# A per-partition sum-of-squares statistic added to the scalar engine's prologue, stored to DRAM and reloaded as a broadcast row

A Trainium2 kernel in raw Bass, reviewed for correctness before it was run.

## The reference

~~~python
import numpy as np
import jax
import jax.numpy as jnp
def _softmax(x, axis=-1):
    return jax.nn.softmax(x, axis=axis)
def _gelu(x):
    return jax.nn.gelu(x, approximate=True)
def _silu(x):
    return jax.nn.silu(x)
def _sigmoid(x):
    return jax.nn.sigmoid(x)
def _layernorm(x, axis=-1, eps=1e-05):
    m = jnp.mean(x, axis=axis, keepdims=True)
    v = jnp.var(x, axis=axis, keepdims=True)
    return (x - m) / jnp.sqrt(v + eps)
def _scatter_add(tgt, idx, src, axis=0):
    return tgt.at[idx].add(src)
def _segment_sum(src, seg, n):
    return jax.ops.segment_sum(src, seg, n)
kernel_name = 'mk_metaformer_d1_conv_nchw128_r2_fd9990'
def setup_inputs(seed: int=0):
    np.random.seed(seed)
    _w = jnp.asarray
    def _rec_inputs():
        import jax
        import jax.numpy as jnp
        _gk = jax.random.key(seed)
        x = -0.0001142 + 0.9999 * jax.random.normal(jax.random.fold_in(_gk, 1), (16, 64, 36, 100), jnp.float32)
        return x
    x = _rec_inputs()
    def _L0_conv_setup():
        import jax, jax.numpy as jnp
        import numpy as np
        B, C, H, W = (16, 64, 36, 100)
        K, PAD = (9, 4)
        def conv1d(x, w):
            return jax.lax.conv_general_dilated(x, w, window_strides=(1,), padding=[(PAD, PAD)], dimension_numbers=('NCH', 'OIH', 'NCH'))
        def sweep_fwd(seq, w):
            def step(carry, row):
                new = row + jax.nn.relu(conv1d(carry, w))
                return (new, new)
            _, out = jax.lax.scan(step, seq[0], seq[1:])
            return jnp.concatenate([seq[:1], out], axis=0)
        def sweep_bwd(seq, w):
            rev = seq[::-1]
            def step(carry, row):
                new = row + jax.nn.relu(conv1d(carry, w))
                return (new, new)
            _, out = jax.lax.scan(step, rev[0], rev[1:-1])
            return jnp.concatenate([seq[:1], out[::-1], seq[-1:]], axis=0)
        key = jax.random.key(seed)
        kx, kd, ku, kr, kl = jax.random.split(key, 5)
        s = 0.03
        return {'x': jax.random.normal(kx, (B, C, H, W), jnp.float32), 'w_d': jax.random.normal(kd, (C, C, 1, K), jnp.float32) * s, 'w_u': jax.random.normal(ku, (C, C, 1, K), jnp.float32) * s, 'w_r': jax.random.normal(kr, (C, C, K, 1), jnp.float32) * s, 'w_l': jax.random.normal(kl, (C, C, K, 1), jnp.float32) * s}
    _L0_conv_all = _L0_conv_setup()
    _L0_conv_in = {k: v for k, v in _L0_conv_all.items() if k in ('w_d', 'w_u', 'w_r', 'w_l')}
    del _L0_conv_all
    def _L0_ffn_setup():
        import jax, jax.numpy as jnp
        import numpy as np
        B, N, D, C, E, K = (8, 4096, 64, 64, 8, 2)
        key = jax.random.key(seed)
        k0, k1, k2 = jax.random.split(key, 3)
        x = jax.random.normal(k0, (B, N, D), dtype=jnp.float32)
        router_w = jax.random.normal(k1, (D, E), dtype=jnp.float32) * 0.05
        router_b = jnp.zeros((E,), dtype=jnp.float32)
        expert_w = jax.random.normal(k2, (E, D, C), dtype=jnp.float32) * (1.0 / np.sqrt(D))
        expert_b = jnp.zeros((E, C), dtype=jnp.float32)
        return {'x': x, 'router_w': router_w, 'router_b': router_b, 'expert_w': expert_w, 'expert_b': expert_b}
    _L0_ffn_all = _L0_ffn_setup()
    _L0_ffn_in = {k: v for k, v in _L0_ffn_all.items() if k in ('router_w', 'router_b', 'expert_w', 'expert_b')}
    del _L0_ffn_all
    return {'x': x, 'L0_conv_w_d': _L0_conv_in['w_d'], 'L0_conv_w_u': _L0_conv_in['w_u'], 'L0_conv_w_r': _L0_conv_in['w_r'], 'L0_conv_w_l': _L0_conv_in['w_l'], 'L0_ffn_router_w': _L0_ffn_in['router_w'], 'L0_ffn_router_b': _L0_ffn_in['router_b'], 'L0_ffn_expert_w': _L0_ffn_in['expert_w'], 'L0_ffn_expert_b': _L0_ffn_in['expert_b']}
def reference(x, L0_conv_w_d, L0_conv_w_u, L0_conv_w_r, L0_conv_w_l, L0_ffn_router_w, L0_ffn_router_b, L0_ffn_expert_w, L0_ffn_expert_b):
    import jax
    import jax.numpy as jnp
    def _L0_conv_ref(x, w_d, w_u, w_r, w_l):
        import jax, jax.numpy as jnp
        import numpy as np
        B, C, H, W = (16, 64, 36, 100)
        K, PAD = (9, 4)
        def conv1d(x, w):
            return jax.lax.conv_general_dilated(x, w, window_strides=(1,), padding=[(PAD, PAD)], dimension_numbers=('NCH', 'OIH', 'NCH'))
        def sweep_fwd(seq, w):
            def step(carry, row):
                new = row + jax.nn.relu(conv1d(carry, w))
                return (new, new)
            _, out = jax.lax.scan(step, seq[0], seq[1:])
            return jnp.concatenate([seq[:1], out], axis=0)
        def sweep_bwd(seq, w):
            rev = seq[::-1]
            def step(carry, row):
                new = row + jax.nn.relu(conv1d(carry, w))
                return (new, new)
            _, out = jax.lax.scan(step, rev[0], rev[1:-1])
            return jnp.concatenate([seq[:1], out[::-1], seq[-1:]], axis=0)
        wd = w_d[:, :, 0, :]
        wu = w_u[:, :, 0, :]
        wr = w_r[:, :, :, 0]
        wl = w_l[:, :, :, 0]
        rows = jnp.transpose(x, (2, 0, 1, 3))
        rows = sweep_fwd(rows, wd)
        rows = sweep_bwd(rows, wu)
        x = jnp.transpose(rows, (1, 2, 0, 3))
        cols = jnp.transpose(x, (3, 0, 1, 2))
        cols = sweep_fwd(cols, wr)
        cols = sweep_bwd(cols, wl)
        return jnp.transpose(cols, (1, 2, 3, 0))
    def _L0_ffn_ref(x, router_w, router_b, expert_w, expert_b):
        import jax, jax.numpy as jnp
        import numpy as np
        B, N, D, C, E, K = (8, 4096, 64, 64, 8, 2)
        router_probs = jax.nn.softmax(x @ router_w + router_b, axis=-1)
        top_p, top_i = jax.lax.top_k(router_probs, K)
        top_p = top_p / jnp.sum(top_p, axis=-1, keepdims=True)
        expert_out = jnp.einsum('bnd,edc->bnec', x, expert_w) + expert_b
        gathered = jnp.take_along_axis(expert_out, top_i[..., None], axis=2)
        return jnp.einsum('bnk,bnkc->bnc', top_p, gathered)
    def _gn(v, G=32, eps=1e-05):
        B_, C_, H_, W_ = v.shape
        g = v.reshape(B_, G, C_ // G, H_, W_)
        m = jnp.mean(g, axis=(2, 3, 4), keepdims=True)
        s = jnp.var(g, axis=(2, 3, 4), keepdims=True)
        return ((g - m) / jnp.sqrt(s + eps)).reshape(v.shape)
    def _ln_c(v, eps=1e-06):
        m = jnp.mean(v, axis=1, keepdims=True)
        s = jnp.var(v, axis=1, keepdims=True)
        return (v - m) / jnp.sqrt(s + eps)
    def _ln_t(v, eps=1e-05):
        m = jnp.mean(v, axis=-1, keepdims=True)
        s = jnp.var(v, axis=-1, keepdims=True)
        return (v - m) / jnp.sqrt(s + eps)
    def _to_tokens(v):
        B_, C_, H_, W_ = v.shape
        return v.reshape(B_, C_, H_ * W_).transpose(0, 2, 1)
    def _from_tokens(t, like):
        B_, C_, H_, W_ = like.shape
        return t.transpose(0, 2, 1).reshape(B_, C_, H_, W_)
    x = x + _L0_conv_ref(_ln_c(x), L0_conv_w_d, L0_conv_w_u, L0_conv_w_r, L0_conv_w_l)
    t = _to_tokens(x)
    t = t + _L0_ffn_ref(_ln_t(t), L0_ffn_router_w, L0_ffn_router_b, L0_ffn_expert_w, L0_ffn_expert_b)
    x = _from_tokens(t, x)
    return x
_drawn_inputs = setup_inputs
def setup_inputs(seed=0):
    import zlib
    import numpy as np
    out = dict(_drawn_inputs(seed))
    spreads = {'L0_ffn_router_b': (0.0, 0.1), 'L0_ffn_expert_b': (0.0, 0.368)}
    factors = {}
    for name, (base, spread) in spreads.items():
        noise = np.random.default_rng([zlib.crc32(name.encode()), seed]).standard_normal(out[name].shape)
        drawn = base * np.exp(spread * noise) if base else spread * noise
        out[name] = jnp.asarray(drawn.astype(out[name].dtype))
    for name, factor in factors.items():
        out[name] = (out[name] * factor).astype(out[name].dtype)
    return out
~~~

## The kernel before

This version passed the check below.

Parts that the change does not touch are left out, as marked.

~~~python
from contextlib import ExitStack
import concourse.bass as bass
from concourse import mybir
F32 = mybir.dt.float32
F32R = mybir.dt.float32r
ALU = mybir.AluOpType
ACT = mybir.ActivationFunctionType
AX = mybir.AxisListType
def metaformer_kernel(nc, x, x_col, w_d, w_u, w_r, w_l, router_w, router_b, expert_w, expert_b, out):
    HP, P, G, W, BG = out.shape
    B, C, H = G * BG, P // 2, 2 * HP
    E = expert_w.shape[0]
    WP = W // 2
    SH = w_d.shape[1]
    SHIFTS = [0, -1, 1, -2, 2]
    REG = B * W
    NV, NH = BG * WP, HP * BG
    CH = 4
    NC = REG // CH
    TN = 128
    TILES = -(-REG // TN)
    TAIL = REG - (TILES - 1) * TN
    NG = TILES * 2
    TC = 3
    NCK = -(-TILES // TC)
    TOKS = TILES * TN
    CLW = P + 2 * E
    BIG = 1.0e30
    ctx = ExitStack()
    with ctx:
        def sb(name, shape, dt=F32):
            return ctx.enter_context(nc.sbuf_tensor(name, shape, dt))
        def sem(name):
            return ctx.enter_context(nc.semaphore(name))
        act_buf = sb("act_buf", [P, HP * REG])
        rows = act_buf[:, :].rearrange("p (h g n) -> p h g n", h=H, g=G)
        cols = act_buf[:, :].rearrange("p (j g w b) -> p j g w b", j=HP, g=G, w=W)
        x_in = sb("x_in", [P, 2, CH, NC])
        COLS = 5
        NBLK = W // COLS
        x_blk = x_in[:, :, :, :].rearrange("p s c n -> p s (c n)")[:, :, 0:COLS * REG * HP // W].rearrange(
            "p s (i g j b) -> p s i g j b", i=COLS, g=G, j=HP)
        parts = sb("parts", [P, 2 * 2 * TOKS], F32R)
        nwv = SH * P
        vw = parts[:, 0:4 * nwv].rearrange("p (k l s m) -> p k l s m", k=2, l=2, s=SH)
        carry = parts[:, 4 * nwv:4 * nwv + 2 * G * NV].rearrange("p (l g n) -> p l g n", l=2, g=G)
        tok = parts[:, :].rearrange("p (s l n) -> p s l n", s=2, l=2)
        NSM = NG * E
        scratch = sb("scratch", [P, 2 * E * P + 6 * NSM])
        raw_w = scratch[:, 0:2 * nwv].rearrange("p (k s m) -> p k s m", k=2, s=SH)
        new_row = scratch[:, 0:2 * 2 * G * NV].rearrange("p (a q g n) -> p a q g n", a=2, q=2, g=G)
        sm = scratch[:, 2 * E * P:].rearrange("p (k n e) -> p k n e", k=6, e=E)
        logit, hit, first = (sm[:, k] for k in range(3))
        gate = [sm[:, 3], sm[:, 4]]
        raw_logit = sm[:, 5]
        xt = x_in[:, :, :, :].rearrange("p s c n -> p (s c n)")
        tl = xt[:, 0:NCK * TC * CLW].rearrange("p (b t n) -> p b t n", b=NCK, t=TC)
        sqt = xt[:, NCK * TC * CLW:TC * (NCK * CLW + 2 * P)].rearrange("p (b t n) -> p b t n", b=2, t=TC)
        stat = sb("stat", [P, 3, 2, 2 * TC])
        late = sb("late", [P, SH * 2 * P])
        hw = late[:, 0:2 * nwv].rearrange("p (k s m) -> p k s m", k=2, s=SH)
        more = sb("more", [P, E * P])
        x_parts = sb("x_parts", [P, 2, 2, NC], F32R)
        sq_parts = parts[:, 2 * 2 * TOKS - 2 * 2 * NC:].rearrange("p (b l n) -> p b l n", b=2, l=2)
        early = act_buf[:, (HP - 8) * REG:(HP - 8) * REG + 3 * 4 * NC].rearrange("p (k b n) -> p k b n", k=3, b=4)
        kbuf = sb("kbuf", [P, G, HP, BG])
        spare = sb("spare", [P, 3 * 2 * NC])
        sq, lnv, rstd = (spare[:, 2 * NC * k:2 * NC * (k + 1)].rearrange("p (b n) -> p b n", b=2) for k in range(3))
        gated = [scratch[:, 0:E * P], scratch[:, E * P:2 * E * P], late[:, 0:E * P], more[:, :],
                 spare[:, 0:E * P], spare[:, E * P:2 * E * P]]
        gated = [g.rearrange("p (e m) -> p e m", e=E) for g in gated]
        ident = sb("ident", [P, P])
        mean_w = sb("mean_w", [P, P])
        cl_w = sb("cl_w", [P, CLW])
        center_w = cl_w[:, 0:P]
        mean_r = sb("mean_r", [P, P], F32R)
        center_r = sb("center_r", [P, P], F32R)
        eps_c = sb("eps_c", [P, 3])
        rank_w = sb("rank_w", [P, NG, E])
        ew = sb("ew", [P, E * C + E])
        eb = sb("eb", [P, E * C + E])
        em = sb("em", [P, 2, E * C], F32R)
        best = sb("best", [P, 3, NG])
        twin = [ctx.enter_context(nc.psum_tensor(f"twin{i}", [P, 2, 512], F32)) for i in range(4)]
        banks = [twin[i // 2][:, i % 2] for i in range(8)]
        CONV = [0, 1]
        CEN, VAR = [2, 3], [4, 5]
        CEN0, VAR0 = [2, 3, 6, 7], [4, 5]
        FRONT = CH + 2
        SUMS, LOG, CTB = [4, 5], 6, 7
        PREP = [6, 7]
        FILL_CT, FILL_TB = [7, 0, 1, 2, 3], [4, 5, 7, 4, 5]
        ACT_TILES = (9, 11, 12)
        COPY_TILES = (0, 6, 7, 8, 10)
        TERMS = [(0, 0), (0, 1), (1, 0)]
        LAG = 3
        SEQ = 2 * TILES
        QUAD = 4
        GROUPS = -(-TILES // QUAD)
        def act_gates(j, p):
            tiles = ACT_TILES + COPY_TILES
            return len(tiles) * j + sum(a <= p for a in tiles)
        bias_row = banks[LOG][:, 2 * NSM + 3 * NG:2 * NSM + 3 * NG + E]
        def stage_of(k):
            k = k % SEQ
            return k if k < 6 else (k - 6) % 5
        def stage(slot, p):
            return gated[stage_of(TILES * slot + p)]
        def stage_age(slot, p):
            k = TILES * slot + p
            return next(d for d in range(1, SEQ + 1) if stage_of(k - d) == stage_of(k))
        def tiles_of(c):
            return range(TC * c, min(TC * (c + 1), TILES))
        def later(n):
            return not isinstance(n, int) or n > 0
        NCST = 4 + E + 3 + 1
        SMN = 17
        GAP_STEP = 8
        EX_STEP = 12
        TURN_AT = [(0, 0), (1, 1), (2, 1), (3, 1), (4, 1)]
        COPY_AT = [(0, 0), (1, 0), (2, 1), (3, 1), (4, 1)]
        VAR_AT = [(0, 0), (2, 0), (3, 0), (3, 2), (4, 2)]
        INV_AT = [(2, 1), (3, 1), (4, 0), (5, 1), (6, 0)]
        SCALE_AT = [(2, 0), (3, 0), (4, 0), (4, 0), (4, 0)]
        BACK_AT = [(5, 1), (7, 0), (7, 1), (9, 0), (11, 0)]
        HIGH_AT = [(6, 0), (6, 1), (8, 0), (8, 1), (10, 1)]
        LOW_AT = [(5, 2), (7, 0), (7, 2), (9, 0), (11, 0)]
        STEP_AT = [(6, 2), (7, 1), (7, 1), (8, 0), (8, 0), (8, 1), (9, 0), (10, 0), (10, 2), (11, 0), (11, 0), (11, 1), (11, 1), (12, 0), (12, 1), (12, 1), (12, 2)]
        EXP_AT = (10, 1)
        def at(table, p, place):
            return [c for c, when in enumerate(table) if when == (p, place)]
        s_wd = sem("s_wd")
        s_wu = sem("s_wu")
        s_wcol = sem("s_wcol")
        s_eraw = sem("s_eraw")
        s_x = [[sem(f"s_x{slot}{g}") for g in range(G)] for slot in range(2)]
        s_id0 = sem("s_id0")
        s_id = sem("s_id")
        s_cst = sem("s_cst")
        s_wh = sem("s_wh")
        s_wv = sem("s_wv")
        s_cmean = sem("s_cmean")
        s_em = sem("s_em")
        s_cr = sem("s_cr")
        s_row0 = sem("s_row0")
        s_xp = sem("s_xp")
        s_sqa = sem("s_sqa")
        s_sqb = sem("s_sqb")
        s_d = sem("s_d")
        s_sq = sem("s_sq")
        s_v = sem("s_v")
        s_ln = sem("s_ln")
        s_r = sem("s_r")
        s_xn = sem("s_xn")
        s_h = [sem(f"s_h{g}") for g in range(G)]
        s_l = [sem(f"s_l{g}") for g in range(G)]
        s_mm = [sem(f"s_mm{g}") for g in range(G)]
        s_new = [sem(f"s_new{g}") for g in range(G)]
        s_trv = sem("s_trv")
        s_tra = sem("s_tra")
        s_k = [sem(f"s_k{g}") for g in range(G)]
        s_hm = [sem(f"s_hm{g}") for g in range(G)]
        s_xc = [sem("s_xc0"), sem("s_xc1")]
        s_cb = [sem(f"s_cb{g}") for g in range(G)]
        s_ct = sem("s_ct")
        s_sq2 = sem("s_sq2")
        s_cp = sem("s_cp")
        s_vr = sem("s_vr")
        s_ln2 = sem("s_ln2")
        s_r2 = sem("s_r2")
        s_xn2 = sem("s_xn2")
        s_tb = sem("s_tb")
        s_th = sem("s_th")
        s_tl = sem("s_tl")
        s_sm = sem("s_sm")
        s_ex = sem("s_ex")
        s_p = sem("s_p")
        s_g = sem("s_g")
        s_ga = sem("s_ga")
        s_ps = sem("s_ps")
        s_y = sem("s_y")
        s_o = sem("s_o")
        s_out = sem("s_out")
        block = ctx.enter_context(nc.Block())
        def halves(slot):
            return x_in[:, slot].rearrange("p (g a) n -> p g (a n)", g=G)
        @block.sync
        def _(sp):
            def load(j, slot):
                for g in range(G):
                    sp.dma_start(halves(slot)[:, g], x[j, :, g]).then_inc(s_x[slot][g], 16)
            load(0, 0)
            load(1, 1)
            sp.dma_start(raw_w[:, 1], w_u).then_inc(s_wu, 16)
            sp.dma_start(hw[:, 0], w_r).then_inc(s_wcol, 16)
            sp.dma_start(hw[:, 1], w_l).then_inc(s_wcol, 16)
            for q in range(2):
                half = slice(q * C, (q + 1) * C)
                sp.dma_start(ew[half, 0:E * C].rearrange("p (e c) -> p e c", e=E),
                              expert_w.rearrange("e d c -> d e c")).then_inc(s_eraw, 16)
                sp.dma_start(ew[half, E * C:], router_w).then_inc(s_eraw, 16)
            sp.dma_start(eb[:, 0:E * C],
                          expert_b.rearrange("(o e) c -> o (e c)", o=1).broadcast_to([P, E * C])).then_inc(s_eraw, 16)
            sp.dma_start(eb[:, E * C:], router_b.rearrange("(o e) -> o e", o=1).broadcast_to([P, E])).then_inc(s_eraw, 16)
            with sp.Fori(1, HP // 2) as i:
                for slot in range(2):
                    sp.wait_ge(s_d, 2 * CH * i - CH + CH * slot)
                    load(2 * i + slot, slot)
            def load_columns(k, slot):
                sp.dma_start(x_in[:, slot].rearrange("p c n -> p (c n)")[:, 0:COLS * REG * HP // W], x_col[k]).then_inc(s_xc[slot], 16)
            for slot in range(2):
                sp.wait_ge(s_d, CH * (HP - 1 + slot))
                load_columns(slot, slot)
            with sp.Fori(1, NBLK // 2) as i:
                for slot in range(2):
                    for g in range(G):
                        sp.wait_ge(s_cb[g], W + 2 * COLS * (i - 1) + COLS * (slot + 1) - 1)
                    load_columns(2 * i + slot, slot)
            def store(j):
                sp.wait_ge(s_o, 2 + GROUPS * (j + 1))
                for g in range(G):
                    sp.dma_start(out[j, :, g], cols[:, j, g]).then_inc(s_out, 16)
            with sp.Fori(0, HP) as j:
                store(j)
            sp.wait_ge(s_out, HP * 32)
        @block.gpsimd
        def _(pool):
            nc.gpsimd.memset(ident[:, :], 0.0).then_inc(s_id0, 1)
            pool.wait_ge(s_id0, 1)
            nc.gpsimd.affine_select(out=ident[:, :], in_=ident[:, :], compare_op=ALU.not_equal, fill=1.0,
                                    base=0, pattern=[[-1, P]], channel_multiplier=1).then_inc(s_id, 1)
            zero = eps_c[:, 2:3]
            def split_x(slot, c, n, b):
                m = n - FRONT
                src = x_in[:, slot, c]
                pool.wait_ge(s_d, n - 1)
                nc.gpsimd.tensor_tensor(x_parts[:, b, 0], src, zero.to_broadcast([P, NC]), ALU.add).then_inc(s_xp, 1)
                pool.wait_ge(s_xp, 2 * m + 1)
                nc.gpsimd.tensor_tensor(x_parts[:, b, 1], src, x_parts[:, b, 0].bitcast(F32), ALU.subtract).then_inc(s_xp, 1)
            pool.wait_ge(s_cst, NCST)
            for c in range(FRONT - CH, CH):
                pool.wait_ge(s_x[1][c // 2], 16)
                split_x(1, c, CH + c, c % 2)
            with pool.Fori(1, HP // 2) as i:
                for slot in range(2):
                    for c in range(CH):
                        pool.wait_ge(s_x[slot][c // 2], 16 * (i + 1))
                        split_x(slot, c, CH * (2 * i + slot) + c, c % 2)
            def copy_back(u, i, slot, w):
                for g in range(G):
                    pool.wait_ge(s_k[g], u + 1)
                    nc.gpsimd.tensor_tensor(cols[:, :, g, w], kbuf[:, g], x_blk[:, slot, i, g], ALU.add).then_inc(s_cb[g], 1)
            def columns(k, slot, visit, count=COLS):
                pool.wait_ge(s_xc[slot], 16 * visit)
                for i in range(count):
                    copy_back(k * COLS + (W - 1 + i), i, slot, k * -COLS + (W - 1 - i))
            for slot in range(2):
                columns(slot, slot, 1)
            with pool.Fori(1, NBLK // 2 - 1) as k:
                for slot in range(2):
                    columns(2 * k + slot, slot, k + 1)
            columns(NBLK - 2, 0, NBLK // 2)
            columns(NBLK - 1, 1, NBLK // 2, COLS - 1)
            for g in range(G):
                t = cols[:, :, g, 0]
                nc.gpsimd.tensor_tensor(t, t, x_blk[:, 1, COLS - 1, g], ALU.add).then_inc(s_cb[g], 1)
            def pair_sums(j, slot, p):
                pool.wait_ge(s_g, TILES * j + p + 1)
                if p in ACT_TILES + COPY_TILES:
                    pool.wait_ge(s_ga, act_gates(j, p))
                buf = stage(slot, p)
                if p in COPY_TILES:
                    odd = buf[:, :, C:P]
                    scl = gate[slot][:, 2 * p + 1].unsqueeze(2).to_broadcast([P, E, C])
                    nc.gpsimd.tensor_tensor(odd, odd, scl, ALU.mult).then_inc(s_ps, 1)
                    return
                nc.gpsimd.tensor_tensor(buf[:, 0:4], buf[:, 0:4], buf[:, 4:8], ALU.add).then_inc(s_ps, 1)
            def scale_tokens(j, slot, c):
                n, b, k = NCK * j + c, (slot + c) % 2, len(tiles_of(c))
                inv = stat[:, 2, b, 0:2 * k].rearrange("p (t q) -> p t q", q=2).unsqueeze(3)
                lg = raw_logit[:, 2 * TC * c:2 * TC * c + 2 * k].rearrange("p (t q) e -> p t q e", q=2)
                xl = tl[:, c, 0:k, P:].rearrange("p t (q e) -> p t q e", q=2)
                xn = tl[:, c, 0:k, 0:P].rearrange("p t (q c) -> p t q c", q=2)
                pool.wait_ge(s_cp, n + 1)
                pool.wait_ge(s_r2, n + 1)
                if c == 0 and later(j):
                    pool.wait_ge(s_sm, SMN * (j - 1) + 1)
                nc.gpsimd.tensor_tensor(lg, xl, inv.to_broadcast([P, k, 2, E]), ALU.mult)
                nc.gpsimd.tensor_tensor(xn, xn, inv.to_broadcast([P, k, 2, C]), ALU.mult).then_inc(s_xn2, 1)
            def region(j, slot, now):
                for p in range(TILES):
                    for place in range(2):
                        if place == 1:
                            pair_sums(j, slot, p)
                        if now is not None:
                            for c in at(SCALE_AT, p, place):
                                scale_tokens(now, 1 - slot, c)
            for c in range(NCK):
                scale_tokens(0, 0, c)
            region(0, 0, 1)
            with pool.Fori(1, HP // 2 - 1) as i:
                region(2 * i - 1, 1, 2 * i)
                region(2 * i, 0, 2 * i + 1)
            region(HP - 3, 1, HP - 2)
            region(HP - 2, 0, HP - 1)
            region(HP - 1, 1, None)
        @block.scalar
        def _(act):
            act.dma_start(raw_w[:, 0], w_d).then_inc(s_wd, 16)
            nc.scalar.preload_act_table_set("natural_log_exp_and_others")
            def square(n, b):
                act.wait_ge(s_d, n + 1)
                for dst in (sq_parts[:, b, 0], sq[:, b]):
                    act.activation(dst, banks[CEN[b]][:, 0:NC], ACT.Square).then_inc(s_sqa, 1)
            def inv_std(n, b):
                act.wait_ge(s_v, n + 1)
                act.wait_ge(s_xn, n + 1)
                act.activation(lnv[:, b], banks[VAR[b]][:, 0:NC], ACT.Ln, bias=eps_c[:, 0:1]).then_inc(s_ln, 1)
                act.wait_ge(s_ln, n + 1)
                act.activation(rstd[:, b], lnv[:, b], ACT.Exp, scale=-0.5).then_inc(s_r, 1)
            def first_rows(g):
                act.wait_ge(s_row0, 2 * (g + 1))
                act.activation(carry[:, 0, g], rows[:, 0, g], ACT.Copy).then_inc(s_h[g], 1)
            act.wait_ge(s_cst, NCST)
            act.wait_ge(s_wd, 16)
            act.activation(vw[:, 0, 0], raw_w[:, 0], ACT.Copy).then_inc(s_wh, 1)
            def square_front(k):
                act.wait_ge(s_d, k + 1)
                act.activation(early[:, 0, k % 4], banks[CEN0[k % 4]][:, 0:NC], ACT.Square).then_inc(s_sq, 1)
            def inv_std_front(k):
                act.wait_ge(s_v, k + 1)
                if k >= 4:
                    act.wait_ge(s_xn, k - 1)
                act.activation(early[:, 1, k % 4], banks[VAR0[k % 2]][:, 0:NC], ACT.Ln, bias=eps_c[:, 0:1]).then_inc(s_ln, 1)
                act.wait_ge(s_ln, k + 1)
                act.activation(early[:, 2, k % 4], early[:, 1, k % 4], ACT.Exp, scale=-0.5).then_inc(s_r, 1)
            for k in range(CH + 1):
                if k < CH:
                    square_front(k)
                if k >= 1:
                    inv_std_front(k - 1)
                if k in (2, 4):
                    first_rows(k // 2 - 1)
            for k in range(CH, FRONT):
                square_front(k)
                inv_std_front(k)
            def down_round(t, g):
                act.wait_ge(s_new[g], t)
                act.activation(carry[:, 0, g], rows[:, t, g], ACT.Copy).then_inc(s_h[g], 1)
            def down_pair(i, norm=(0, 1, 2, 3)):
                for m in range(CH):
                    if m in norm:
                        square(CH * i + FRONT + m, m % 2)
                    down_round(2 * i + 1 + m // G, m % G)
                    if m in norm:
                        inv_std(CH * i + FRONT + m, m % 2)
            down_pair(0)
            down_pair(1)
            act.wait_ge(s_wu, 16)
            act.activation(vw[:, 1, 0], raw_w[:, 1], ACT.Copy).then_inc(s_wh, 1)
            with act.Fori(1, (HP - 2) // 2) as i:
                for u in range(2):
                    down_pair(2 * i + u)
            down_pair(HP - 2, (0, 1))
            for g in range(G):
                down_round(H - 1, g)
            def round_row(t, par, q):
                for g in range(G):
                    act.wait_ge(s_new[g], t)
                    act.activation(carry[:, 0, g], new_row[:, par, q, g], ACT.Copy).then_inc(s_h[g], 1)
            def move_cross(j, par):
                for g in range(G):
                    for q in range(2):
                        dst = cols[q * C:(q + 1) * C, j, g].rearrange("p (w a) b -> p w a b", a=2)[:, :, 1 - q]
                        src = new_row[(1 - q) * C:(2 - q) * C, par, q, g].rearrange("p (w b) -> p w b", b=BG)
                        act.activation(dst, src, ACT.Copy).then_inc(s_tra, 1)
            round_row(H, 1, 0)
            act.wait_ge(s_trv, G)
            move_cross(HP - 1, 1)
            with act.Fori(0, (HP - 2) // 2) as i:
                for par in range(2):
                    t = 4 * i + 2 * par + H + 1
                    round_row(t, par, 1)
                    round_row(t + 1, par, 0)
                    move_cross(HP - 2 - par - 2 * i, par)
            round_row(2 * H - 3, 0, 1)
            for g in range(G):
                act.wait_ge(s_new[g], 2 * H - 2)
            move_cross(0, 0)
            def copy_back(u, w):
                for g in range(G):
                    act.wait_ge(s_k[g], u + 1)
                    act.activation(cols[:, :, g, w], kbuf[:, g], ACT.Copy).then_inc(s_cb[g], 1)
            with act.Fori(1, W - 1) as u:
                copy_back(u, u)
            def copy_tokens(j, slot, c, bank=CTB):
                n, b, k = NCK * j + c, (slot + c) % 2, len(tiles_of(c))
                src = banks[bank][:, 0:TC * CLW].rearrange("p (t n) -> p t n", t=TC)[:, 0:k]
                act.wait_ge(s_ct, n + 1)
                if later(n - 1):
                    act.wait_ge(s_vr, n - 1)
                if later(j):
                    act.wait_ge(s_tb, n - NCK + 1)
                act.activation(sqt[:, b, 0:k], src[:, :, 0:P], ACT.Square).then_inc(s_sq2, 1)
                act.activation(tl[:, c, 0:k], src, ACT.Copy).then_inc(s_cp, 1)
            def inv_std_tokens(j, slot, c):
                n, b, k = NCK * j + c, (slot + c) % 2, len(tiles_of(c))
                act.wait_ge(s_vr, n + 1)
                if later(n - 1):
                    act.wait_ge(s_xn2, n - 1)
                act.activation(stat[:, 1, b, 0:2 * k], stat[:, 0, b, 0:2 * k], ACT.Ln, bias=eps_c[:, 1:2], scale=1.0 / C).then_inc(s_ln2, 1)
                act.wait_ge(s_ln2, n + 1)
                act.activation(stat[:, 2, b, 0:2 * k], stat[:, 1, b, 0:2 * k], ACT.Exp, scale=-0.5).then_inc(s_r2, 1)
            def first_part(j, slot, c, bank=CTB):
                n, k = NCK * j + c, len(tiles_of(c))
                act.wait_ge(s_tb, n + 1)
                if c == 0 and later(j - 1):
                    act.wait_ge(s_p, TILES * (j - 1))
                act.activation(tok[:, slot, 0, TC * TN * c:TC * TN * c + TN * k], banks[bank][:, 0:TN * k],
                               ACT.Identity, bias=1.0).then_inc(s_th, 1)
            def exponential(j):
                act.wait_ge(s_sm, SMN * j + GAP_STEP)
                act.activation(best[:, 1], best[:, 0], ACT.Exp).then_inc(s_ex, 1)
            def gate_odd(j, slot, p):
                n = TILES * j + p
                act.wait_ge(s_sm, SMN * (j + 1))
                if later(n - stage_age(slot, p) + 1):
                    act.wait_ge(s_y, n - stage_age(slot, p) + 1)
                act.wait_ge(s_p, n + 1)
                if p in COPY_TILES:
                    src = twin[(TILES * slot + p) % 2][:, 1, :].rearrange("p (e c) -> p e c", e=E)
                    act.activation(stage(slot, p)[:, :, C:P], src, ACT.Copy).then_inc(s_ga, 1)
                    return
                for e in range(E):
                    last = act.activation(stage(slot, p)[:, e, C:P], twin[(TILES * slot + p) % 2][:, 1, e * C:(e + 1) * C],
                                          ACT.Copy, scale=gate[slot][:, 2 * p + 1, e:e + 1])
                last.then_inc(s_ga, 1)
            def region(j, slot, now):
                for p in range(TILES):
                    for place in range(2):
                        if place == 1 and p in ACT_TILES + COPY_TILES:
                            gate_odd(j, slot, p)
                        if now is not None:
                            if EXP_AT == (p, place):
                                exponential(now)
                            for c in at(HIGH_AT, p, place):
                                first_part(now, 1 - slot, c)
                            for c in at(INV_AT, p, place):
                                inv_std_tokens(now, 1 - slot, c)
                            for c in at(COPY_AT, p, place):
                                copy_tokens(now, 1 - slot, c)
            for c in range(NCK + 2):
                if c < NCK:
                    copy_tokens(0, 0, c, FILL_CT[c])
                if 1 <= c <= NCK:
                    inv_std_tokens(0, 0, c - 1)
                if c >= 2:
                    first_part(0, 0, c - 2, FILL_TB[c - 2])
            exponential(0)
            region(0, 0, 1)
            with act.Fori(1, HP // 2 - 1) as i:
                region(2 * i - 1, 1, 2 * i)
                region(2 * i, 0, 2 * i + 1)
            region(HP - 3, 1, HP - 2)
            region(HP - 2, 0, HP - 1)
            region(HP - 1, 1, None)
        @block.vector
        def _(dve):
            nc.vector.memset(best[:, :, :], 0.0).then_inc(s_xn, 2)
            nc.vector.memset(lnv[:, 0, 0:1], 0.0).then_inc(s_o, 2)
            nc.vector.memset(lnv[:, 0, 1:2], 0.0).then_inc(s_tra, 1)
            for g in range(G):
                nc.vector.memset(lnv[:, 1, g:g + 1], 0.0).then_inc(s_cb[g], 1)
            for q in range(2):
                for a in range(2):
                    nc.vector.memset(mean_w[q * C:(q + 1) * C, a * C:(a + 1) * C],
                                     1.0 / C if a == q else 0.0).then_inc(s_cst, 1)
            for e in range(E):
                nc.vector.memset(rank_w[:, :, e], float(E - e)).then_inc(s_cst, 1)
            nc.vector.memset(eps_c[:, 0:1], 1.0e-6).then_inc(s_cst, 1)
            nc.vector.memset(eps_c[:, 1:2], 1.0e-5).then_inc(s_cst, 1)
            nc.vector.memset(eps_c[:, 2:3], 0.0).then_inc(s_cst, 1)
            dve.wait_ge(s_id, 1)
            dve.wait_ge(s_cst, 4)
            nc.vector.tensor_tensor(center_w[:, :], ident[:, :], mean_w[:, :], ALU.subtract).then_inc(s_cst, 1)
            dve.wait_ge(s_cst, NCST)
            nc.vector.tensor_copy(mean_r[:, :], mean_w[:, :]).then_inc(s_cr, 1)
            nc.vector.tensor_copy(center_r[:, :], center_w[:, :]).then_inc(s_cr, 1)
            def low_weights(k):
                dve.wait_ge(s_wh, k + 1)
                nc.vector.tensor_tensor(vw[:, k, 1], raw_w[:, k], vw[:, k, 0].bitcast(F32), ALU.subtract).then_inc(s_wv, 1)
            def normalise_row(n, j, c, q, centred, inv):
                g, a = c // 2, c % 2
                half = slice(q * C, (q + 1) * C)
                dve.wait_ge(s_r, n + 1)
                return nc.vector.tensor_tensor(rows[a * C:(a + 1) * C, 2 * j + q, g], centred[half], inv[half], ALU.mult)
            def normalise_rows(n, b, j, c):
                for q in range(2):
                    last = normalise_row(n, j, c, q, banks[CEN[b]][:, 0:NC], rstd[:, b])
                last.then_inc(s_xn, 1)
            def normalise_front(k, q):
                return normalise_row(k, k // CH, k % CH, q, banks[CEN0[k % 4]][:, 0:NC], early[:, 2, k % 4])
            low_weights(0)
            for g in range(G):
                for k in range(2 * g, 2 * g + 2):
                    normalise_front(k, 0).then_inc(s_row0, 1)
                dve.wait_ge(s_h[g], 1)
                nc.vector.tensor_tensor(carry[:, 1, g], rows[:, 0, g], carry[:, 0, g].bitcast(F32),
                                        ALU.subtract).then_inc(s_l[g], 1)
            for k in range(CH):
                normalise_front(k, 1).then_inc(s_xn, 1)
            for k in range(CH, FRONT):
                normalise_front(k, 0)
                normalise_front(k, 1).then_inc(s_xn, 1)
            def down_step(t, g, between):
                row = rows[:, t, g]
                dve.wait_ge(s_mm[g], t)
                nc.vector.scalar_tensor_tensor(row, banks[CONV[g]][:, 0:NV], 0.0, row, ALU.max, ALU.add).then_inc(s_new[g], 1)
                between()
                dve.wait_ge(s_h[g], t + 1)
                nc.vector.tensor_tensor(carry[:, 1, g], row, carry[:, 0, g].bitcast(F32), ALU.subtract).then_inc(s_l[g], 1)
            def down_pair(i, norm=(0, 1, 2, 3), finish=(0, 1, 2, 3)):
                for m in range(CH):
                    def between():
                        if m in norm:
                            dve.wait_ge(s_sqa, 2 * (CH * i + m + 1))
# ... lines 527 to 575 left out
            PM = 2 * G
# ... lines 577 to 602 left out
            for g in range(G):
                nc.vector.tensor_copy(kbuf[:, g], cols[:, :, g, 0]).then_inc(s_k[g], 1)
            def col_step(u, w):
                for g in range(G):
                    dve.wait_ge(s_hm[g], u)
                    dve.wait_ge(s_cb[g], u)
                    nc.vector.scalar_tensor_tensor(kbuf[:, g], banks[CONV[g]][:, 0:NH].rearrange("p (j b) -> p j b", j=HP), 0.0,
                                                   cols[:, :, g, w], ALU.max, ALU.add).then_inc(s_k[g], 1)
            with dve.Fori(1, W) as u:
# ... lines 612 to 726 left out
        def _(pe):
# ... lines 728 to 766 left out
            def variance_front(k):
                pe.wait_ge(s_sq, k + 1)
                if k >= 2:
                    pe.wait_ge(s_ln, k - 1)
                mm(banks[VAR0[k % 2]][:, 0:NC], mean_w[:, :], early[:, 0, k % 4],
                   start=True, stop=True).then_inc(s_v, 1)
            def down_pair(i, norm=(0, 1, 2, 3), finish=(0, 1, 2, 3)):
# ... lines 774 to 800 left out
            pe.wait_ge(s_eraw, 6 * 16)
            mm(banks[PREP[0]][:, 0:E * C], mean_w[:, :], ew[:, 0:E * C], start=True, stop=True)
            mm(banks[PREP[1]][:, 0:E], mean_w[:, :], ew[:, E * C:], start=True, stop=True).then_inc(s_cmean, 1)
            with pe.Fori(2, HP - 2) as i:
                down_pair(i)
# ... lines 806 to 812 left out
            def col_step(u, k):
                for g in range(G):
                    pe.wait_ge(s_k[g], u)
                    for si, s in enumerate(SHIFTS):
                        lo, hi = max(0, -s), min(HP, HP - s)
                        last = mm(banks[CONV[g]][:, lo * BG:hi * BG], hw[:, k, si],
                                  kbuf[:, g, lo + s:hi + s].rearrange("p j b -> p (j b)"),
                                  start=si == 0, stop=si == SH - 1)
                    last.then_inc(s_hm[g], 1)
# ... lines 822 to 914 left out
_INS = ['x', 'x_col', 'L0_conv_w_d', 'L0_conv_w_u', 'L0_conv_w_r', 'L0_conv_w_l',
        'L0_ffn_router_w', 'L0_ffn_router_b', 'L0_ffn_expert_w', 'L0_ffn_expert_b']
GROUPS_OF_BATCH = 2
# ... lines 918 to 940 left out
def kernel(**inputs):
# ... lines 942 to 947 left out
    for name in _INS:
# ... lines 949 to 956 left out
        args.append(nc.dram_tensor(name, a.shape, mybir.dt.from_np(a.dtype), kind="ExternalInput").ap())
    b, c, h, w = shape
    laid = [h // 2, 2 * c, GROUPS_OF_BATCH, w, b // GROUPS_OF_BATCH]
    args.append(nc.dram_tensor("result", laid, F32, kind="ExternalOutput").ap())
# ... lines 961 to 964 left out
~~~

## The change

Before the first weight split, the scalar engine squares a 64-column piece of the downward-sweep weights, shifted by the `mean_w` column, and sums each partition through the accumulator output. The statistic goes to a small DRAM tensor and comes back broadcast over 64 partitions, which turns a column of partitions into a row. Buffers whose main use lies later in the kernel serve as scratch. One new semaphore, `s_tq`, puts the three steps in order, and the sweeps and the expert stage stay as they were.

~~~diff
--- before.py
+++ after.py
@@ -129,8 +129,9 @@
         EXP_AT = (10, 1)
         def at(table, p, place):
             return [c for c, when in enumerate(table) if when == (p, place)]
         s_wd = sem("s_wd")
+        s_tq = sem("s_tq")
         s_wu = sem("s_wu")
         s_wcol = sem("s_wcol")
         s_eraw = sem("s_eraw")
         s_x = [[sem(f"s_x{slot}{g}") for g in range(G)] for slot in range(2)]
@@ -322,8 +323,15 @@
                 act.wait_ge(s_row0, 2 * (g + 1))
                 act.activation(carry[:, 0, g], rows[:, 0, g], ACT.Copy).then_inc(s_h[g], 1)
             act.wait_ge(s_cst, NCST)
             act.wait_ge(s_wd, 16)
+            t_ss = nc.dram_tensor("t_ss", [2, 128, 2], F32).ap()
+            act.activation(late[:, 1000:1064], raw_w[:, 0, 0, 0:64], ACT.Square, bias=mean_w[:, 0:1], accum_out=spare[:, 2000:2001]).then_inc(s_tq, 1)
+            act.wait_ge(s_tq, 1)
+            act.dma_start(t_ss[0], spare[:, 2000:2002]).then_inc(s_tq, 16)
+            act.wait_ge(s_tq, 17)
+            act.dma_start(kbuf[0:64, 0, 0:16, 0:8].rearrange("p a b -> p (a b)"), t_ss[0, 0:64].rearrange("(o p) a -> o (p a)", o=1).broadcast_to([64, 128])).then_inc(s_tq, 16)
+            act.wait_ge(s_tq, 33)
             act.activation(vw[:, 0, 0], raw_w[:, 0], ACT.Copy).then_inc(s_wh, 1)
             def square_front(k):
                 act.wait_ge(s_d, k + 1)
                 act.activation(early[:, 0, k % 4], banks[CEN0[k % 4]][:, 0:NC], ACT.Square).then_inc(s_sq, 1)
~~~

## The check

The check is the build for the chip, then a run in the instruction-level simulator with its race detector on. The run must end, and the outputs must be finite and agree with the reference within bounds. The ways it can end:

A. it passes
B. a data race: two accesses to the same memory (SBUF, PSUM or DRAM) that nothing orders, a PSUM bank conflict among them
C. a semaphore race: a wait that different increments can meet, or an increment or clear that is not ordered with a wait and can change what the wait sees
D. deadlock or hang: instructions wait on each other for ever, whether the build finds the cycle, the simulator stops, or the run times out
E. NaN or inf turns up in an output or on the way
F. wrong values: finite, but they differ from the reference by more than the check allows
G. a read of memory that was never written or still holds another tile's data, or an access out of bounds
H. the build refuses the kernel: no space, an operand or instruction that the hardware rules do not allow, or a check of the builder such as low-precision accumulation
I. the chip stops the program with an error

## The review, before the run

The sizes that matter are HP=18, P=128, G=2, BG=8, NC=400, SH=5, nwv=640, E=8.

**Scratch output in `late` (least trusted).**
- `late` is `[P, SH * 2 * P]`, so it has 1280 columns. `hw = late[:, 0:2 * nwv]` covers all 1280, so no column is spare.
- The new `act.activation(late[:, 1000:1064], ...)` therefore lands in `hw[:, 1]` (columns 640 to 1279), at offsets 360 to 423. That is shift 2, m 104 to 127, and shift 3, m 0 to 39.
- The other writer is on the sync engine: `sp.dma_start(hw[:, 1], w_l).then_inc(s_wcol, 16)`. It is issued in the prologue with no wait before it.
- Before its write, ACT has waited only for `s_cst` (DVE memsets and the subtract) and `s_wd` (its own load of `w_d`). Neither depends on `s_wcol`. The sync stream waits for nothing from ACT before that DMA.
- The two writes to the same bytes are therefore unordered in both directions. Issuing from different engines gives no order, and completion of the `w_d` DMA says nothing about the `w_l` DMA.
- By size, about 1.6 MB of `x` and 0.65 MB of `w_u` and `w_r` sit ahead of `w_l` on the sync queue. The `w_l` transfer is probably pending or in flight when ACT writes. The values may well survive, because the DMA would overwrite the squares. In the other order, `w_l` would be corrupted for the second column sweep. A race detector should object whichever way the timing falls.

**`spare[:, 2000:2002]`.**
- `rstd` is `spare[:, 1600:2400]`, so these columns are `rstd[:, 1, 0:2]`. ACT itself writes them later, after the `s_tq` waits.
- The early DVE memsets touch only `lnv`, at columns 800, 801, 1200 and 1201.
- `accum_out` fills column 2000 only. Column 2001 has never been written, yet the store `act.dma_start(t_ss[0], spare[:, 2000:2002])` reads it. In the simulator that column is NaN, which would travel through `t_ss` into every odd column of the kbuf block if no check stopped the store.
- Even then it would never reach an output, because `tensor_copy(kbuf[:, g], cols[:, :, g, 0])` replaces all of `kbuf` before the column sweep. A check on uninitialised reads or on NaN could still stop here. The read comes after the ACT write above, so the race has the earlier claim.

**`kbuf`.** The reload is finished at `wait_ge(s_tq, 33)`, before ACT raises `s_wh`. DVE waits on `s_wh` in `low_weights(0)`, long before its `kbuf` copy, so this is ordered.

**DRAM round trip.** The store is complete at `wait_ge(s_tq, 17)` before the load is issued, so the write and read of `t_ss[0]` are ordered.

**Counts on `s_tq`.** It goes 1, then 1+16=17, then 33. Each wait precedes the next increment, so no wait can be met by a different increment. Nothing else uses the semaphore and the code is outside every loop. No cycle appears, because the `w_d` load and the constants do not depend on the new code.

**Inputs.** `raw_w[:, 0]` is covered by `s_wd` and `mean_w` by `s_cst`. The later `vw[:, 0, 0]` copy still reads an unchanged `raw_w`.

**Shapes.** `kbuf[0:64, 0, 0:16, 0:8]` merges to 64 by 128 with unit step. `t_ss[0, 0:64]` becomes 1 by 128 and is broadcast with the idiom already used for `expert_b`. Square is already used in the kernel. The accumulator keyword and the internal DRAM tensor are new here and leave a small risk of a build refusal.

**Numerics.** The statistic is never consumed, so accuracy is affected only through the clobbered weights.

Chances: A 4%, B 70%, C 1%, D 1%, E 7%, F 2%, G 11%, H 4%, I 0%.

Forecast: B

## The result

The version failed with a data race.

~~~text
RaceCondition: Single-core race (core 0)
WRITE(late) without proper synchronization with prior op WRITE(late) that updates s_wcol to 32, but this WRITE only waited on s_wcol >= 0. The prior op is SDMA packets on HWDGE queue of SP (qSPDynamicHW) engines 0,1,2,3,4,5,6,7,8,9,10,11,12,13,14,15 (#6 on engine 0).
Prior Instruction I-58 :  SP DMACopy out=[dt.float32@late_set+640:[[1280, 128], [1, 640]]] in=[dt.float32@L0_conv_w_l_set:[[640, 128], [1, 640]]] queue=qSPDynamicHW mode=Copy oob_is_err=True cce_op=AluOpType.bypass single_packet=False ant_dge_precooked=True  update:S[s_wcol]+=16
Current Instruction I-1092 : ACT Activation wait:S[s_wd]>=16 out=[dt.float32@late_set+1000:[[1280, 128], [1, 64]], dt.float32@spare_set+2000:[[2400, 128], [1, 1]]] in=[dt.float32@scratch_set:[[3296, 128], [1, 64]], dt.float32@mean_w_set:[[128, 128], [1, 1]], 1, 0] func=ActivationFunctionType.Square  update:S[s_tq]++1
~~~

## The repair

A later version passed the same check. Against the failing version:

~~~diff
--- before.py
+++ after.py
@@ -319,19 +319,20 @@
                 act.activation(lnv[:, b], banks[VAR[b]][:, 0:NC], ACT.Ln, bias=eps_c[:, 0:1]).then_inc(s_ln, 1)
                 act.wait_ge(s_ln, n + 1)
                 act.activation(rstd[:, b], lnv[:, b], ACT.Exp, scale=-0.5).then_inc(s_r, 1)
             def first_rows(g):
                 act.wait_ge(s_row0, 2 * (g + 1))
                 act.activation(carry[:, 0, g], rows[:, 0, g], ACT.Copy).then_inc(s_h[g], 1)
             act.wait_ge(s_cst, NCST)
             act.wait_ge(s_wd, 16)
             t_ss = nc.dram_tensor("t_ss", [2, 128, 2], F32).ap()
-            act.activation(late[:, 1000:1064], raw_w[:, 0, 0, 0:64], ACT.Square, bias=mean_w[:, 0:1], accum_out=spare[:, 2000:2001]).then_inc(s_tq, 1)
+            act.activation(more[:, 0:64], raw_w[:, 0, 0, 0:64], ACT.Square, bias=mean_w[:, 0:1], accum_out=spare[:, 2000:2001])
+            act.activation(more[:, 64:128], raw_w[:, 0, 0, 0:64], ACT.Square, bias=mean_w[:, 0:1], accum_out=spare[:, 2001:2002]).then_inc(s_tq, 1)
             act.wait_ge(s_tq, 1)
             act.dma_start(t_ss[0], spare[:, 2000:2002]).then_inc(s_tq, 16)
             act.wait_ge(s_tq, 17)
             act.dma_start(kbuf[0:64, 0, 0:16, 0:8].rearrange("p a b -> p (a b)"), t_ss[0, 0:64].rearrange("(o p) a -> o (p a)", o=1).broadcast_to([64, 128])).then_inc(s_tq, 16)
             act.wait_ge(s_tq, 33)
             act.activation(vw[:, 0, 0], raw_w[:, 0], ACT.Copy).then_inc(s_wh, 1)
             def square_front(k):
                 act.wait_ge(s_d, k + 1)
                 act.activation(early[:, 0, k % 4], banks[CEN0[k % 4]][:, 0:NC], ACT.Square).then_inc(s_sq, 1)
~~~

## Why

**The fault.** The ACT prologue used columns of `late` as scratch for the squares:

`act.activation(late[:, 1000:1064], raw_w[:, 0, 0, 0:64], ACT.Square, ...)`

`late` is allocated as `sb("late", [P, SH * 2 * P])`, which is 5 · 2 · 128 = 1280 columns. The view `hw = late[:, 0:2 * nwv]`, with nwv = 640, covers all of them. Plane `hw[:, 1]` is columns 640 to 1279, so columns 1000 to 1063 lie inside it.

The sync engine fills that plane with `sp.dma_start(hw[:, 1], w_l).then_inc(s_wcol, 16)`. This is the second DMA on `s_wcol`; the first, for `w_r`, takes the semaphore to 16 and this one takes it to 32.

Before its write, ACT waits for `s_cst` and then for `act.wait_ge(s_wd, 16)`. The first counts early constant writes by DVE, the second ACT's own load of `w_d`. Neither implies that the `w_l` DMA has finished. In the other direction, sync issues that DMA with no wait in front of it, so nothing holds it back until after ACT's write.

The tool message matches this. I-58 writes `late_set+640` for 640 elements and takes `s_wcol` to 32. I-1092 writes `late_set+1000` for 64 elements, with `s_wcol` waited on only to `>= 0`.

**The repair.** One change removes the race: the squares go to `more[:, 0:64]`. In the lines shown, `more` is used only as one of the `gated` staging buffers of the expert stage, much later, and no prologue DMA fills it. The two writers no longer share bytes. That is a cure, and the passing run agrees.

Adding `act.wait_ge(s_wcol, 32)` before the old line would have been no cure (not run). It would answer the message, but the squares would then land on finished `w_l` weights: shift 2, m 104 to 127, and shift 3, m 0 to 39. The code shows `hw[:, k, si]` as the matmul operand in `col_step`, so the second column sweep would use wrong weights.

The second activation, into `more[:, 64:128]` with `accum_out=spare[:, 2001:2002]`, has nothing to do with the race. It fills column 2001, which the store `spare[:, 2000:2002]` reads and which the failing version never wrote before that store. Moving `.then_inc(s_tq, 1)` to it follows from there now being two activations. The DRAM round trip, the `kbuf` load and the `s_tq` counts are unchanged.

**Not settled.** The failing run stopped at the race, so it does not show whether the read of column 2001 would have failed next. Both changes came in one version, and no run tries either alone. The message names the DMA as the prior operation, but does not show which bytes would have remained in `late`.

## On a chip

It could do harm: if the squares landed after the `w_l` data, part of `hw[:, 1]` would hold squares and the second column sweep would be wrong, and nothing in the code shown would report it; in the other order the DMA overwrites them harmlessly, since nothing reads the squares. This rests on the code and on the Trainium skill's page "DMA: Bandwidth & Descriptors", which gives the full completion count as the only sign that a DMA's data has landed. No run on a chip is shown, so which order would occur is open.

## The review in hindsight

The review was right, in cause and in letter. The deciding step was to count the width of the buffer against the view over it: "`late` is `[P, SH * 2 * P]`, so it has 1280 columns. `hw = late[:, 0:2 * nwv]` covers all 1280, so no column is spare." From there it found the second writer, the `w_l` load, and checked both directions: "Neither depends on `s_wcol`" and "The sync stream waits for nothing from ACT before that DMA." The tool reported the same pair.

It also put the race ahead of the read of unwritten column 2001, because the activation precedes the store in ACT's stream. The failing run stopped at the activation, as that ordering predicts. The later version fills column 2001 too, though no run shows what that read alone would have done.

## What to carry to other kernels

When a change borrows a corner of an existing buffer as scratch, compute the columns and compare them with every view over that buffer, including those filled by DMAs issued earlier on another engine. A wait on one load's semaphore is not by itself a wait for a load issued on another engine; look for the semaphore of the DMA that fills those bytes. Before adding the wait that a race message points to, check whether the bytes are needed afterwards: if they hold live data, that wait lets the scratch overwrite them, so the scratch has to move or the fill has to be ordered after its last use.
